# A change to a kernel

A Trainium2 kernel in Tile. Each change is traced through the code before it is run; then its result is given, and at the end why.

## The inputs

From the reference program:

~~~python
kernel_name = 'mk_prb_d1_jaxref_r4_37ef63'
_drawn_inputs = setup_inputs
def setup_inputs(seed: int=0):
    np.random.seed(seed)
    _w = jnp.asarray
    def _L0_attn_setup():
        import jax, jax.numpy as jnp
        import numpy as np
        B, S, E, H = (4, 1024, 256, 16)
        D = E // H
        def _xavier(key, out_f, in_f):
            lim = float(np.sqrt(6.0 / (in_f + out_f)))
            return jax.random.uniform(key, (out_f, in_f), jnp.float32, -lim, lim)
        def _feature_map(t):
            return jax.nn.elu(t) + 1.0
        key = jax.random.key(seed)
        ks = jax.random.split(key, 9)
        x = jax.random.normal(ks[0], (B, S, E), jnp.float32)
        Wq = _xavier(ks[1], E, E)
        Wk = _xavier(ks[2], E, E)
        Wv = _xavier(ks[3], E, E)
        Wo = _xavier(ks[4], E, E)
        bq = jnp.zeros((E,), jnp.float32)
        bk = jnp.zeros((E,), jnp.float32)
        bv = jnp.zeros((E,), jnp.float32)
        bo = jnp.zeros((E,), jnp.float32)
        return {'x': x, 'Wq': Wq, 'bq': bq, 'Wk': Wk, 'bk': bk, 'Wv': Wv, 'bv': bv, 'Wo': Wo, 'bo': bo}
    _L0_attn_in = _L0_attn_setup()
    def _L0_ffn_setup():
        import jax, jax.numpy as jnp
        import numpy as np
        N, T, D = (4, 1024, 256)
        NUM_EXPERTS = 8
        EXPERT_CAP = 2.0
        MLP_RATIO = 4
        HIDDEN = MLP_RATIO * D
        key = jax.random.key(seed)
        k1, k2, k3, k4 = jax.random.split(key, 4)
        x = jax.random.normal(k1, (N, T, D), dtype=jnp.float32)
        gate_w = jax.random.truncated_normal(k2, -2.0, 2.0, (D, NUM_EXPERTS), dtype=jnp.float32) * 0.02
        w1 = jax.random.normal(k3, (NUM_EXPERTS, D, HIDDEN), dtype=jnp.float32) * 0.02
        w2 = jax.random.normal(k4, (NUM_EXPERTS, HIDDEN, D), dtype=jnp.float32) * 0.02
        return {'x': x, 'gate_w': gate_w, 'w1': w1, 'w2': w2}
    _L0_ffn_in = _L0_ffn_setup()
    _d = {'L0_attn_x': _L0_attn_in['x'], 'L0_attn_Wq': _L0_attn_in['Wq'], 'L0_attn_bq': _L0_attn_in['bq'], 'L0_attn_Wk': _L0_attn_in['Wk'], 'L0_attn_bk': _L0_attn_in['bk'], 'L0_attn_Wv': _L0_attn_in['Wv'], 'L0_attn_bv': _L0_attn_in['bv'], 'L0_attn_Wo': _L0_attn_in['Wo'], 'L0_attn_bo': _L0_attn_in['bo'], 'L0_ffn_gate_w': _L0_ffn_in['gate_w'], 'L0_ffn_w1': _L0_ffn_in['w1'], 'L0_ffn_w2': _L0_ffn_in['w2']}
    _x0 = _d['L0_attn_x']
    _d['L0_attn_x'] = jax.random.normal(jax.random.fold_in(jax.random.key(seed), 1), (16, 1024, 256), dtype=_x0.dtype)
    del _x0
    return _d
def setup_inputs(seed=0):
    import zlib
    import numpy as np
    out = dict(_drawn_inputs(seed))
    spreads = {'L0_attn_bq': (0.0, 0.8),
     'L0_attn_bk': (0.0, 0.8),
     'L0_attn_bv': (0.0, 0.1),
     'L0_attn_bo': (0.0, 0.1)}
    factors = {'L0_attn_Wq': 7.54, 'L0_attn_Wk': 4.179}
    for name, (base, spread) in spreads.items():
        noise = np.random.default_rng([zlib.crc32(name.encode()), seed]).standard_normal(out[name].shape)
        drawn = base * np.exp(spread * noise) if base else spread * noise
        out[name] = jnp.asarray(drawn.astype(out[name].dtype))
    for name, factor in factors.items():
        out[name] = (out[name] * factor).astype(out[name].dtype)
    return out
~~~

## The kernel

This version passes the check below. Parts that the changes do not touch are left out, as marked.

~~~python
from contextlib import ExitStack
import concourse.bass as bass
import concourse.tile as tile
from concourse import mybir
from concourse.masks import make_identity
from concourse._compat import with_exitstack
F32 = mybir.dt.float32
BF16 = mybir.dt.bfloat16
U32 = mybir.dt.uint32
AF = mybir.ActivationFunctionType
ALU = mybir.AluOpType
AX = mybir.AxisListType
P = 128
LN_EPS = 1e-5
Z_EPS = 1e-6
HD = 16
CAP = 2.0
@with_exitstack
def tile_linear_attn_expert_choice_moe(
    ctx: ExitStack,
    tc: tile.TileContext,
    x: bass.AP,
# ... lines 23 to 34 left out
):
    nc = tc.nc
    B, S, E = x.shape
    NE = gate_w.shape[1]
    HID = w1.shape[2]
    NJ = S // P
    NC = E // P
    NH = HID // P
    K = int(CAP * S / NE)
    NS = K // P
    NHALF = S // 512
    G0 = 4
    G1 = G0 + (B - G0) // 2
    GROUPS = [range(0, G0), range(G0, G1), range(G1, B)]
    ROWS = [len(g) * NE for g in GROUPS]
    SPAN = [32, 64, 64]
    XR = E + NE
    ROUNDS = K // 8
    const = ctx.enter_context(tc.tile_pool(name="const", bufs=1))
    dram = ctx.enter_context(tc.tile_pool(name="dram", bufs=1, space=bass.MemoryType.DRAM))
    psum = ctx.enter_context(tc.tile_pool(name="psum", bufs=8, space=bass.MemoryType.PSUM))
    wpool = ctx.enter_context(tc.tile_pool(name="wpool", bufs=2))
    kpool = ctx.enter_context(tc.tile_pool(name="kpool", bufs=1))
    gpool = ctx.enter_context(tc.tile_pool(name="gpool", bufs=3))
    def bank(name):
        return psum.tile([P, 512], F32, tag="bank", name=name)
    xg = [dram.tile([S, XR], F32, tag=f"xg{b}", name=f"xg{b}") for b in range(B)]
    acc = [dram.tile([S, E], F32, tag=f"acc{b}", name=f"acc{b}") for b in range(B)]
    xa = [dram.tile([S, E], F32, tag=f"xa{b}", name=f"xa{b}") for b in range(B)]
    ident = const.tile([P, P], F32, name="ident")
    make_identity(nc, ident)
    mask = const.tile([P, P // HD, HD], F32, name="mask")
    nc.gpsimd.memset(mask, 1.0)
    nc.gpsimd.affine_select(
        out=mask, in_=mask, compare_op=ALU.is_ge, fill=0.0, base=0,
        pattern=[[-HD, P // HD], [0, HD]], channel_multiplier=1,
    )
    nc.gpsimd.affine_select(
        out=mask, in_=mask, compare_op=ALU.is_ge, fill=0.0, base=HD - 1,
        pattern=[[HD, P // HD], [0, HD]], channel_multiplier=-1,
    )
    maskf = mask.rearrange("p a b -> p (a b)")
    ones = const.tile([P, P], F32, name="ones")
    nc.gpsimd.memset(ones, 1.0)
    mhalf = const.tile([P, NJ], F32, name="mhalf")
    nc.gpsimd.memset(mhalf, -0.5)
    KG = E + NE
    wq_sb = const.tile([P, NC, E], F32, name="wq_sb")
    wkg_sb = const.tile([P, NC, KG], F32, name="wkg_sb")
    wv_sb = const.tile([P, NC, E], F32, name="wv_sb")
    wo_sb = const.tile([P, NC, E], F32, name="wo_sb")
    bqc = const.tile([P, NC], F32, name="bqc")
    bq_sb = const.tile([P, E], F32, name="bq_sb")
    bk_sb = const.tile([P, KG], F32, name="bk_sb")
    bv_sb = const.tile([P, NC], F32, name="bv_sb")
    bo_sb = const.tile([P, E], F32, name="bo_sb")
    def load_first_weights():
        nc.scalar.dma_start(wkg_sb[:, :, 0:E], wkT.rearrange("(c p) o -> p c o", p=P))
        nc.scalar.dma_start(wkg_sb[:, :, E:KG], gate_w.rearrange("(c p) e -> p c e", p=P))
        nc.gpsimd.memset(bk_sb[:, E:KG], 0.0)
        nc.scalar.dma_start(bk_sb[:, 0:E], bk.partition_broadcast(P))
    def load_other_weights():
        nc.sync.dma_start(wq_sb, wqT.rearrange("(c p) o -> p c o", p=P))
        nc.sync.dma_start(bqc, bq)
        nc.sync.dma_start(wv_sb, wvT.rearrange("(c p) o -> p c o", p=P))
        nc.sync.dma_start(wo_sb, woT.rearrange("(c p) o -> p c o", p=P))
        nc.sync.dma_start(bv_sb, bv.rearrange("(c p) -> p c", p=P))
        nc.sync.dma_start(bo_sb, bo.partition_broadcast(P))
    def add_one():
        nc.gpsimd.tensor_scalar(bk_sb[:, 0:E], bk_sb[:, 0:E], 1.0, None, ALU.add)
    def spread_bq(diag):
        for c in range(NC):
            nc.vector.tensor_scalar(diag[:, c, :], ident, bqc[:, c : c + 1], None, ALU.mult)
        pb = bank("pb")
        nc.tensor.matmul(
            pb[:, 0:E], ones, diag.rearrange("p c f -> p (c f)"), start=True, stop=True
        )
        nc.vector.tensor_scalar(bq_sb, pb[:, 0:E], 1.0, None, ALU.add)
    def load_w1(g, e):
        w1_sb = wpool.tile([P, NC, HID], F32, tag="w1", name=f"w1_{g}_{e}")
        wq4 = w1[e].rearrange("(q c i) f -> q i c f", q=4, c=NC)
        for q in range(4):
            nc.sync.dma_start(w1_sb[32 * q : 32 * q + 32, :, :], wq4[q])
        return w1_sb
    def load_w2(pool, g, e):
        halves = []
        for i in range(2):
            half = pool.tile([P, NH // 2, E], F32, tag=f"w2{i}", name=f"w2{i}_{g}_{e}", bufs=1)
            nc.sync.dma_start(
                half, w2[e].rearrange("(i c p) d -> i p c d", i=2, p=P)[i]
            )
            halves.append(half)
        return halves
    HALF = S // 2
    probs = [
        kpool.tile([P, NJ // 2, 2, SPAN[h]], F32, tag=f"probs{h}", name=f"probs{h}")
        for h in range(3)
    ]
    for h in range(3):
        if SPAN[h] > ROWS[h]:
            nc.gpsimd.memset(probs[h][:, :, :, ROWS[h] :], 0.0)
    idxT = [
        kpool.tile([P, NS, ROWS[h]], U32, tag=f"idxT{h}", name=f"idxT{h}") for h in range(3)
    ]
    def row_of(b):
        h = next(h for h in range(3) if b in GROUPS[h])
        return h, (b - GROUPS[h].start) * NE
    def topk(h):
        r0, at, m = ROWS[h], SPAN[h], 2 * SPAN[h]
        buf = kpool.tile([P, HALF + 2 * K], F32, tag="cur", name=f"cur{h}")
        cur = buf[0:m, 0:HALF]
# ... lines 146 to 153 left out
        idx = kpool.tile([m, K], U32, tag="idx", name=f"idx{h}")
        top = kpool.tile([m, K], F32, tag="top", name=f"top{h}")
# ... lines 156 to 167 left out
        idf = kpool.tile([m, K], F32, tag="idf", name=f"idf{h}")
        nc.vector.tensor_copy(idf, idx)
        bv, bi = buf[0:r0, HALF : HALF + K], buf[0:r0, HALF + K : HALF + 2 * K]
        nc.vector.tensor_copy(bv, top[at : at + r0, ::-1])
        nc.vector.tensor_scalar(bi, idf[at : at + r0, ::-1], float(HALF), None, ALU.add)
        yield
        first = idf[0:r0, :]
        nc.vector.tensor_tensor(bv, top[0:r0, :], bv, ALU.is_ge)
        nc.vector.tensor_tensor(first, first, bi, ALU.subtract)
        yield
        nc.vector.tensor_tensor(first, first, bv, ALU.mult)
        nc.vector.tensor_tensor(first, first, bi, ALU.add)
        yield
        pi = bank(f"pi{h}")
# ... lines 182 to 190 left out
    def advance(gen, n):
        for _ in range(n):
            if gen is not None:
                next(gen, None)
    def index(e, b0, q):
        b = b0 + q // NS
        h, r0 = row_of(b)
        return b, idxT[h][:, q % NS, r0 + e : r0 + e + 1]
    NQ = 2 * NS
    def gather(h, e, b0):
        rows = gpool.tile([P, NQ, XR], F32, tag="rows", name=f"rows{e}_{b0}")
        for q in range(NQ):
            b, ix = index(e, b0, q)
            nc.gpsimd.indirect_dma_start(
                out=rows[:, q, :], out_offset=None, in_=xg[b],
                in_offset=bass.IndirectOffsetOnAxis(ap=ix, axis=0),
            )
        return rows
    def attention(xpool, apool, tpool, zpool, first_units):
        zero = zpool.tile([P, 2 * E], F32, name="zero")
        nc.gpsimd.memset(zero, 0.0)
        class Batch:
            def __init__(self, b):
                self.b = b
        def load_x(t):
            t.x = [
                xpool.tile([P, NJ // 2, E], F32, tag="x", name=f"x{t.b}_{g}", bufs=4)
                for g in range(2)
            ]
            for g in range(2):
                nc.sync.dma_start(
                    t.x[g],
                    x[t.b].rearrange("(j p) d -> p j d", p=P)[:, 4 * g : 4 * g + 4, :],
                )
        def new_stats(t):
            t.st = tpool.tile([P, NJ, 6], F32, tag="st", name=f"st{t.b}")
            t.mv = tpool.tile([P, NJ, 2], F32, tag="mv", name=f"mv{t.b}")
            t.var = tpool.tile([P, NJ], F32, tag="var", name=f"var{t.b}")
            t.rstd = tpool.tile([P, NJ], F32, tag="rstd", name=f"rstd{t.b}")
            t.nm = tpool.tile([P, NJ], F32, tag="nm", name=f"nm{t.b}")
        def moments(t, j):
            nc.vector.bn_stats(out=t.st[:, j, :], in_=t.x[j // 4][:, j % 4, :])
        def deviations(t, js):
            for j in range(js.start, js.stop):
                nc.vector.bn_aggr(out=t.mv[:, j, :], in_=t.st[:, j, :])
            nc.vector.tensor_scalar(t.nm[:, js], t.mv[:, js, 0], -1.0, None, ALU.mult)
            nc.gpsimd.tensor_scalar(t.var[:, js], t.mv[:, js, 1], LN_EPS, None, ALU.add)
            nc.gpsimd.tensor_tensor(t.rstd[:, js], t.var[:, js], mhalf[:, js], ALU.pow)
            nc.gpsimd.tensor_tensor(t.nm[:, js], t.nm[:, js], t.rstd[:, js], ALU.mult)
        def new_xn(t):
            t.xn = xpool.tile([P, NJ, XR], F32, tag="xn", name=f"xn{t.b}", bufs=3)
        def normalize(t, js, shared=False):
            for j in range(js.start, js.stop):
                row, xrow = t.xn[:, j, 0:E], t.x[j // 4][:, j % 4, :]
                if shared and j % 2:
# ... lines 246 to 248 left out
                    )
                else:
                    nc.scalar.activation(
                        row, xrow, AF.Identity,
                        scale=t.rstd[:, j : j + 1], bias=t.nm[:, j : j + 1],
                    )
        def transpose_x(t, g):
            if g == 0:
                t.xnT = xpool.tile([P, NC, S], F32, tag="xnT", name=f"xnT{t.b}")
            for c in range(NC):
                pt = bank(f"xt{t.b}_{g}_{c}")
                for j in range(4):
                    nc.tensor.transpose(
                        pt[:, j * P : (j + 1) * P],
                        t.xn[:, 4 * g + j, c * P : (c + 1) * P],
                        ident,
                    )
                nc.scalar.copy(t.xnT[:, c, g * 512 : (g + 1) * 512], pt)
        def key(t, j):
            if j == 0:
                t.kk = xpool.tile([P, NJ, KG], F32, tag="kk", name=f"kk{t.b}")
            pk = bank(f"pk{t.b}_{j}")
            for d in range(NC):
                nc.tensor.matmul(
                    pk[:, 0:KG], t.xnT[:, d, j * P : (j + 1) * P], wkg_sb[:, d, :],
                    start=(d == 0), stop=(d == NC - 1),
                )
            nc.vector.tensor_tensor(t.kk[:, j, :], pk[:, 0:KG], bk_sb, ALU.add)
        def exp_of(t, name, g, of):
            e = tpool.tile([P, 4, E], F32, tag="e", name=f"{name}e{t.b}_{g}", bufs=3)
            nc.scalar.activation(e, of, AF.Relu, bias=1.0, scale=-1.0)
            nc.scalar.activation(e, e, AF.Exp, scale=-1.0)
            return e
        def elu(of, e):
            nc.vector.tensor_tensor(of, of, e, ALU.max)
        def khalf(t, g):
            return t.kk[:, 4 * g : 4 * g + 4, 0:E]
        def gate_exp(t):
            lg = t.kk[:, :, E:KG]
            t.mx = tpool.tile([P, NJ], F32, tag="mx", name=f"mx{t.b}")
            nc.vector.tensor_reduce(t.mx, lg, AX.X, ALU.max)
            t.ex = tpool.tile([P, NJ, NE], F32, tag="ex", name=f"ex{t.b}")
            nc.vector.tensor_tensor(
                t.ex, lg, t.mx.unsqueeze(2).to_broadcast([P, NJ, NE]), ALU.subtract
            )
            nc.scalar.activation(t.ex, t.ex, AF.Exp)
        def gate(t):
            sm = tpool.tile([P, NJ], F32, tag="sm", name=f"sm{t.b}")
            nc.vector.tensor_reduce(sm, t.ex, AX.X, ALU.add)
            rs = tpool.tile([P, NJ], F32, tag="rs", name=f"rs{t.b}")
# ... lines 299 to 306 left out
            )
            nc.sync.dma_start(xg[t.b].rearrange("(j p) d -> p j d", p=P), t.xn)
        def key_sum(t):
            s4 = tpool.tile([P, 4, E], F32, tag="s4", name=f"s4{t.b}", bufs=1)
            nc.gpsimd.tensor_tensor(s4, t.kk[:, 0:4, 0:E], t.kk[:, 4:8, 0:E], ALU.add)
            nc.gpsimd.tensor_tensor(s4[:, 0:2, :], s4[:, 0:2, :], s4[:, 2:4, :], ALU.add)
            nc.gpsimd.tensor_tensor(s4[:, 0, :], s4[:, 0, :], s4[:, 1, :], ALU.add)
            t.s4 = s4
        def key_sum_all(t):
            ps = bank(f"ps{t.b}")
            nc.tensor.matmul(ps[:, 0:E], ones, t.s4[:, 0, :], start=True, stop=True)
            t.ks = apool.tile([P, E], F32, tag="ks", name=f"ks{t.b}", bufs=2)
            nc.scalar.copy(t.ks, ps[:, 0:E])
        def query(t, g, i):
            if g == 0 and i == 0:
                t.q = [
                    apool.tile([P, 4, E], F32, tag="q", name=f"q{t.b}_{k}", bufs=4)
# ... lines 324 to 339 left out
        def query_keys(t, g):
            qk = tpool.tile([P, 4, E], F32, tag="qk", name=f"qk{t.b}_{g}")
            nc.gpsimd.tensor_tensor(
                qk, t.q[g], t.ks.unsqueeze(1).to_broadcast([P, 4, E]), ALU.mult
            )
            return qk
        def divide(t, g, qk):
            den = tpool.tile([P, 4 * E // HD], F32, tag="den", name=f"den{t.b}_{g}")
            nc.vector.tensor_reduce(
                den, qk.rearrange("p j (h f) -> p (j h) f", f=HD), AX.X, ALU.add
            )
            nc.vector.tensor_scalar(den, den, Z_EPS, None, ALU.add)
            nc.vector.reciprocal(den, den)
            qv = t.q[g].rearrange("p j (h f) -> p (j h) f", f=HD)
            nc.gpsimd.tensor_tensor(
                qv, qv, den.unsqueeze(2).to_broadcast([P, 4 * E // HD, HD]), ALU.mult
            )
        def folded_k(t, c):
            if c == 0:
                t.pg = bank(f"pg{t.b}")
            for j in range(NJ):
                nc.tensor.matmul(
                    t.pg[:, c * E : (c + 1) * E],
                    t.xn[:, j, c * P : (c + 1) * P], t.kk[:, j, 0:E],
                    start=(j == 0), stop=(j == NJ - 1),
                )
            if c == NC - 1:
                t.gt = apool.tile([P, NC, E], F32, tag="gt", name=f"gt{t.b}", bufs=2)
                nc.scalar.copy(t.gt, t.pg.rearrange("p (c d) -> p c d", c=NC))
        def folded_v(t):
# ... lines 370 to 377 left out
            t.kv = apool.tile([P, NC, P], F32, tag="kv", name=f"kv{t.b}", bufs=2)
# ... lines 379 to 387 left out
        def folded_o(t):
            pm = bank(f"pm{t.b}")
            for c in range(NC):
                nc.tensor.matmul(
                    pm[:, c * E : (c + 1) * E], t.kv[:, c, :], wo_sb[:, c, :],
                    start=True, stop=True,
                )
            t.mo = apool.tile([P, NC, E], F32, tag="mo", name=f"mo{t.b}", bufs=2)
            nc.scalar.copy(t.mo, pm.rearrange("p (c d) -> p c d", c=NC))
        def transpose_q(t, g):
            qT = apool.tile([P, NC, 4 * P], F32, tag="qT", name=f"qT{t.b}_{g}", bufs=2)
            for c in range(NC):
                pt = bank(f"qt{t.b}_{g}_{c}")
                for j in range(4):
                    nc.tensor.transpose(
                        pt[:, j * P : (j + 1) * P], t.q[g][:, j, c * P : (c + 1) * P], ident
                    )
                nc.scalar.copy(qT[:, c, :], pt)
            return qT
        def load_residual(t, g):
            if t.b < B - 2:
                xr = apool.tile([P, 4, E], F32, tag="xr", name=f"xr{t.b}_{g}", bufs=2)
            else:
                xr = xpool.tile([P, NJ // 2, E], F32, tag="x", name=f"xr{t.b}_{g}", bufs=4)
            nc.sync.dma_start(
                xr, x[t.b].rearrange("(j p) d -> p j d", p=P)[:, 4 * g : 4 * g + 4, :]
            )
            return xr
# ... lines 416 to 429 left out
        def store_attended(t, g, xr):
            queue = nc.gpsimd if t.b >= B - 2 else nc.sync
            queue.dma_start(
                xa[t.b].rearrange("(j p) d -> p j d", p=P)[:, 4 * g : 4 * g + 4, :], xr
            )
        def clear(t):
            nc.sync.dma_start(
                acc[t.b].rearrange("(p a j) d -> p a (j d)", p=P, j=2),
                zero.unsqueeze(1).to_broadcast([P, NJ // 2, 2 * E]),
            )
        ts = [Batch(b) for b in range(B)]
        every = slice(0, NJ)
        halves = [slice(0, NJ // 2), slice(NJ // 2, NJ)]
        gens, first = {}, {}
        def step(b):
            prev = ts[b - 1] if b > 0 else None
            here = ts[b] if 0 <= b < B else None
            next_ = ts[b + 1] if b + 1 < B else None
            ahead = ts[b + 2] if b + 2 < B else None
            early = b == -1
            def top(n):
                if b >= G0 - 1:
                    advance(gens.get(0), n)
            if b + 3 < B:
                load_x(ts[b + 3])
            elif b + 3 == B:
                first["w1"] = load_w1(*first_units[0][0:2])
                first["w2"] = load_w2(wpool, *first_units[0][0:2])
            if 0 <= b - 1 < B - 2:
                prev.xr = {0: load_residual(prev, 0)}
# ... lines 460 to 486 left out
            if early:
                spread_bq(
                    tpool.tile([P, 4, E], F32, tag="qk", name="diag")[:, 0, :].rearrange(
# ... lines 490 to 502 left out
            if b == B - 1:
                advance(gens[0], 3 * ROUNDS + 4)
                first["rows"] = [gather(*u) for u in first_units]
            if here:
                query(here, 0, 1)
# ... lines 508 to 549 left out
            if b == G0 - 2:
                gens[0] = topk(0)
                next(gens[0])
        load_x(ts[0])
        load_first_weights()
        load_x(ts[1])
        load_other_weights()
        for t in ts[0:2]:
# ... lines 558 to 573 left out
        for b in range(-1, B + 1):
            step(b)
        return first, gens[1]
    ET = mybir.EngineType
    every_engine = {ET.PE, ET.DVE, ET.Activation, ET.Pool, ET.SP}
    units = [(h, e, b) for h in range(3) for e in range(NE) for b in GROUPS[h][::2]]
    with ExitStack() as actx:
        xpool = actx.enter_context(tc.tile_pool(name="xpool", bufs=2))
        apool = actx.enter_context(tc.tile_pool(name="apool", bufs=1))
        tpool = actx.enter_context(tc.tile_pool(name="tpool", bufs=2))
        zpool = actx.enter_context(tc.tile_pool(name="zpool", bufs=1))
        with tc.manual_schedule(engines=every_engine):
            first, second = attention(xpool, apool, tpool, zpool, units[0:2])
    with ExitStack() as fctx:
        fpool = fctx.enter_context(
            tc.tile_pool(name="fpool", bufs=1, reuse_waits="tile")
        )
        spool = fctx.enter_context(tc.tile_pool(name="spool", bufs=1, reuse_waits="tile"))
        hpool = fctx.enter_context(tc.tile_pool(name="hpool", bufs=2, reuse_waits="tile"))
        def quadrants(h, e, b0, rows):
            rq = hpool.tile([P, NQ, 4, E // 4], F32, tag="rq", name=f"rq{e}_{b0}")
            for a in range(4):
                for q in range(4):
                    nc.sync.dma_start(
                        rq[32 * q : 32 * q + 32, :, a, :],
                        rows[32 * a : 32 * a + 32, :, q * (E // 4) : (q + 1) * (E // 4)],
                    )
            return rq
        def transposed(h, e, b0, rq):
            xT = hpool.tile([P, NC, NQ * P], F32, tag="xT", name=f"xT{e}_{b0}")
            for c in range(NC):
                nc.vector.transpose(
                    xT[:, c, :].rearrange("p (s i) -> p s i", i=32),
                    rq.rearrange("p s a d -> p (s a) d")[:, :, 32 * c : 32 * c + 32],
                )
            return xT
        HF, HT = HID // 2, NQ * P // 2
        def weight_sums(h, e, w1_sb):
            a11, a12 = w1_sb[:, 0, 0:HF], w1_sb[:, 1, 0:HF]
            a21, a22 = w1_sb[:, 0, HF:HID], w1_sb[:, 1, HF:HID]
            ws = spool.tile([P, 4, HF], F32, tag="ws", name=f"ws{h}_{e}", bufs=2)
            s1, s2, s3, s4 = (ws[:, i, :] for i in range(4))
            todo = [
                (s1, a21, a22, ALU.add), (s2, s1, a11, ALU.subtract),
                (s3, a11, a21, ALU.subtract), (s4, a12, s2, ALU.subtract),
            ]
            return ws, [lambda t=t: nc.gpsimd.tensor_tensor(*t) for t in todo]
        def token_sums(h, e, b0, xT):
            b11, b12 = xT[:, 0, 0:HT], xT[:, 0, HT : 2 * HT]
            b21, b22 = xT[:, 1, 0:HT], xT[:, 1, HT : 2 * HT]
            ts = hpool.tile([P, 4, HT], F32, tag="ts", name=f"ts{e}_{b0}")
            t1, t2, t3, t4 = (ts[:, i, :] for i in range(4))
            nc.vector.tensor_tensor(t1, b12, b11, ALU.subtract)
            nc.vector.tensor_tensor(t2, b22, t1, ALU.subtract)
            nc.vector.tensor_tensor(t3, b22, b12, ALU.subtract)
            nc.vector.tensor_tensor(t4, b21, t2, ALU.subtract)
            return ts
        ND, EH = NH // 2, E // 2
        def out_weights(w2_sb):
            return [(w[:, :, 0:EH], w[:, :, EH:E]) for w in w2_sb]
        def out_weight_sums(h, e, w2_sb):
            (b11, b12), (b21, b22) = out_weights(w2_sb)
            wt = spool.tile([P, 4, ND, EH], F32, tag="wt", name=f"wt{h}_{e}", bufs=2)
            t1, t2, t3, t4 = (wt[:, i, :, :] for i in range(4))
            todo = [
                (t1, b12, b11, ALU.subtract), (t2, b22, t1, ALU.subtract),
                (t3, b22, b12, ALU.subtract), (t4, b21, t2, ALU.subtract),
            ]
            return wt, [lambda t=t: nc.gpsimd.tensor_tensor(*t) for t in todo]
        def both(t):
            return t.rearrange("p (j t) -> p j t", j=2)
        def gelu(out, in_):
            nc.scalar.activation(out, in_, AF.Gelu_apprx_tanh)
        class Unit:
            def __init__(self, h, e, b0):
                self.h, self.e, self.b0 = h, e, b0
                self.hT = hpool.tile([P, NH, NQ * P], F32, tag="hT", name=f"hT{e}_{b0}", bufs=1)
                self.sums = hpool.tile(
                    [P, 2, ND, HT], F32, tag="sums", name=f"sums{e}_{b0}", bufs=1
                )
            def block(self, i, t, r):
                f = i * ND + 2 * r
                return self.hT[:, f : f + 2, t * HT : (t + 1) * HT]
            def half_sum(self, k, r):
                return self.sums[:, k, 2 * r : 2 * r + 2, :]
            def temp(self, tag, r):
                return hpool.tile([P, 2, HT], F32, tag=tag, name=f"{tag}{self.e}_{self.b0}_{r}")
        def layer1(u, xT, ts, w1_sb, ws, pending, between, slot):
            def product(bk, r, w, x, start):
                for j in range(2):
                    f = 2 * r + j
                    nc.tensor.matmul(
                        bk[:, j * HT : (j + 1) * HT], w[:, f * P : (f + 1) * P], x,
                        start=start and j == 0, stop=True, skip_group_check=True,
                    )
            b11, b21, b22 = xT[:, 0, 0:HT], xT[:, 1, 0:HT], xT[:, 1, HT : 2 * HT]
            a11, a12, a22 = w1_sb[:, 0, 0:HF], w1_sb[:, 1, 0:HF], w1_sb[:, 1, HF:HID]
            s1, s2, s3, s4 = (ws[:, i, :] for i in range(4))
            t1, t2, t3, t4 = (ts[:, i, :] for i in range(4))
            kept = []
            for r in range(NH // 4):
# ... lines 675 to 678 left out
                if r:
                    gelu(c22, c22)
                product(pb, r, s2, t2, True)
                if not r:
                    slot("s1")
                u2 = u.temp("u2", r)
                nc.vector.tensor_tensor(u2, both(pb), p1, ALU.add)
                product(pc, r, s1, t1, True)
                if pending:
                    pending.pop()(between)
                product(pa, r, a12, b21, False)
                gelu(u.block(0, 0, r), both(pa))
                slot(f"s{2 + r}")
                product(pb, r, s3, t3, False)
                u3 = u.temp("u3", r)
                nc.vector.tensor_tensor(u3, both(pb), p1, ALU.add)
                c22 = u.block(1, 1, r)
                nc.vector.tensor_tensor(c22, both(pc), u3, ALU.add)
                kept.append((pb, pc, p1, u2))
            gelu(c22, c22)
            for r, (pb, pc, p1, u2) in enumerate(kept):
                product(pc, r, s4, b22, False)
                c12 = u.block(0, 1, r)
                nc.vector.tensor_tensor(c12, both(pc), u2, ALU.add)
                gelu(c12, c12)
                if r:
                    first_sum(u, 0)
                product(pb, r, a22, t4, False)
                c21 = u.block(1, 0, r)
                nc.vector.tensor_tensor(c21, both(pb), p1, ALU.add)
                gelu(c21, c21)
        def first_sum(u, r):
            nc.vector.tensor_tensor(
                u.half_sum(0, r), u.block(0, 1, r), u.block(1, 1, r), ALU.add
            )
        def second_sum(u, r):
            nc.vector.tensor_tensor(
                u.half_sum(1, r), u.half_sum(0, r), u.block(0, 0, r), ALU.subtract
            )
        def third_sum(u, r):
            nc.vector.tensor_tensor(
                u.block(0, 1, r), u.block(0, 0, r), u.block(0, 1, r), ALU.subtract
            )
        def fourth_sum(u, r):
            nc.gpsimd.tensor_tensor(
                u.half_sum(0, r), u.block(1, 0, r), u.half_sum(1, r), ALU.subtract
            )
        def layer2(u, rows, w2_sb, wt, lay_out_next, slot, more_sums):
            (b11, _), (b21, b22) = out_weights(w2_sb)
            t1, t2, t3, t4 = (wt[:, i, :, :] for i in range(4))
            def hidden(i, t):
                return u.hT[:, i * ND : (i + 1) * ND, t * HT : (t + 1) * HT]
            def product(bk, a, b, start=True):
                for k in range(NS):
                    for c in range(ND):
                        nc.tensor.matmul(
                            bk[:, k * EH : (k + 1) * EH], a[:, c, k * P : (k + 1) * P],
                            b[:, c, :], start=start and k == 0 and c == 0, stop=True,
                            skip_group_check=True,
                        )
            def two(bk):
                return bk[:, 0:E].rearrange("p (k d) -> p k d", k=NS)
            def new(k):
                return bank(f"q{k}{u.e}_{u.b0}")
            def temp(tag):
                return u.temp(tag, "y")[:, 0, :].rearrange("p (k d) -> p k d", k=NS)
            def weigh(y, t, k, cols, in_):
                q = t * NS + k
                nc.scalar.activation(
                    y[:, k, cols], in_, AF.Copy, scale=rows[:, q, E + u.e : E + u.e + 1]
                )
            def scatter(y, t, k):
                b, ix = index(u.e, u.b0, t * NS + k)
                nc.gpsimd.indirect_dma_start(
                    out=acc[b], out_offset=bass.IndirectOffsetOnAxis(ap=ix, axis=0),
                    in_=y[:, k, :], in_offset=None, compute_op=ALU.add,
                )
            y0, y1 = (
                hpool.tile([P, NS, E], F32, tag="y", name=f"y{t}{u.e}_{u.b0}", bufs=4)
                for t in range(2)
            )
            px, pw = new("x"), new("w")
            product(px, hidden(0, 0), b11)
            p1 = temp("p1")
            nc.scalar.copy(p1, two(px))
            first_sum(u, 1)
            product(pw, hidden(1, 1), t4)
            for r in range(2):
                second_sum(u, r)
            pz = new("z")
            product(pz, u.sums[:, 0, :, :], t1)
            for r in range(2):
                third_sum(u, r)
                fourth_sum(u, r)
            lay_out_next()
            py = new("y")
            product(py, u.sums[:, 1, :, :], t2)
            u2 = temp("u2")
            nc.vector.tensor_tensor(u2, two(py), p1, ALU.add)
            pv = new("v")
            product(pv, hidden(0, 1), t3)
            u3 = temp("u3")
            nc.vector.tensor_tensor(u3, two(pv), u2, ALU.add)
            nc.vector.tensor_tensor(y1[:, :, EH:E], two(pz), u3, ALU.add)
            nc.vector.tensor_tensor(y1[:, :, 0:EH], two(pw), u3, ALU.add)
            for k in range(NS):
                weigh(y1, 1, k, slice(0, E), y1[:, k, :])
            scatter(y1, 1, 0)
            if more_sums:
                more_sums()
                scatter(y1, 1, 1)
            product(px, hidden(1, 0), b21, False)
            for k in range(NS):
                weigh(y0, 0, k, slice(0, EH), px[:, k * EH : (k + 1) * EH])
            slot("s4")
            product(pz, u.sums[:, 0, :, :], b22, False)
            nc.vector.tensor_tensor(y0[:, :, EH:E], two(pz), u2, ALU.add)
            def rest(between):
                for k in range(NS):
                    weigh(y0, 0, k, slice(EH, E), y0[:, k, EH:E])
                scatter(y0, 0, 0)
                if not more_sums:
                    scatter(y1, 1, 1)
                between()
                scatter(y0, 0, 1)
            return rest
        QT = 4
        NU, LAST = len(units), 4 * QT
        class Finish:
            def __init__(self):
                self.todo = [
                    (b, slice(j, j + 2))
                    for h, e, b0 in units if e == NE - 1
                    for b in (b0 + 1, b0) for j in range(0, NJ, 2)
                ]
                self.x, self.a, self.s = {}, {}, {}
            def part(self, t, p):
                b, j = self.todo[p]
                return t[b].rearrange("(p j) d -> p j d", p=P)[:, j, :]
            def load_x(self, p):
                self.x[p] = fpool.tile([P, 2, E], F32, tag="fx", name=f"fx{p}", bufs=8)
                nc.sync.dma_start(self.x[p], self.part(xa, p))
            def load_a(self, p):
                self.a[p] = hpool.tile([P, 2, E], F32, tag="fa", name=f"fa{p}", bufs=8)
                nc.sync.dma_start(self.a[p], self.part(acc, p))
            def parts_of(self, tiles, n):
                return [
                    t.rearrange("p a b -> p (a b)")[:, 2 * E * k : 2 * E * (k + 1)]
                    .rearrange("p (j d) -> p j d", d=E)
                    for t in tiles for k in range(n)
                ]
            def load_last_x(self):
                def tile(pool, tag, shape, bufs):
                    return pool.tile(shape, F32, tag=tag, name=f"fx_{tag}", bufs=bufs)
                four, two = [P, 4, 2 * E], [P, 4, E]
                parts = self.parts_of([tile(spool, "wt", four, 2)], 4)
                parts += self.parts_of([tile(wpool, f"w2{k}", two, 1) for k in range(2)], 2)
                parts += self.parts_of(
                    [tile(wpool, "w1", four, 2), tile(spool, "ws", four, 2)], 4
                )
                for p, t in enumerate(parts, len(self.todo) - LAST):
                    self.x[p] = t
                    nc.sync.dma_start(t, self.part(xa, p))
            def load_last_a(self):
                tiles = [
                    hpool.tile([P, 4, E], F32, tag=tag, name=f"fa_{tag}{k}")
                    for k, tag in enumerate(("rq", "rq", "xT", "ts"))
                ]
                for p, t in enumerate(self.parts_of(tiles, 2), len(self.todo) - 2 * QT):
                    self.a[p] = t
                    nc.sync.dma_start(t, self.part(acc, p))
            def cast(self, p):
                self.s[p] = hpool.tile([P, 2, E], BF16, tag="fb", name=f"fb{p}", bufs=5)
                nc.scalar.copy(self.s[p], self.a[p])
            def bias(self, p, engine=nc.vector):
                t = self.x[p]
                engine.tensor_tensor(
                    t, t, bo_sb.unsqueeze(1).to_broadcast([P, 2, E]), ALU.add
                )
            def add(self, p):
                nc.vector.tensor_tensor(self.x[p], self.x[p], self.s[p], ALU.add)
                nc.sync.dma_start(self.part(out, p), self.x[p])
        def plan():
            done, at = Finish(), {}
            def put(n, place, step, *args):
                at.setdefault((n, place), []).append(lambda: step(*args))
            of = [[p for p, (b, _) in enumerate(done.todo) if b in g] for g in GROUPS]
            ends = [max(n for n, u in enumerate(units) if u[0] == h) + 2 for h in range(3)]
            for k, p in enumerate(of[0]):
                n = ends[0] + k
                put(n - 1, "first", done.load_x, p)
                put(n - 1, "first", done.load_a, p)
                put(n, "s2", done.cast, p)
                put(n, "s2", done.bias, p)
                put(n, "s3", done.add, p)
            for k, p in enumerate(of[1]):
                n = ends[1] + k // 2
                put(n - 1, "first", done.load_x, p)
                put(n - 1, "first", done.load_a, p)
                put(n, "s2", done.cast, p)
                put(n, "s1" if k % 2 == 0 else "s2", done.bias, p)
                put(n, "s3" if k % 2 == 0 else "s4", done.add, p)
            first, second, third = (of[2][i * 2 * QT : (i + 1) * 2 * QT] for i in range(3))
            assert len(of[2]) == 6 * QT
            for k, p in enumerate(first):
                put(NU - 5, "first", done.load_x, p)
                put(NU - 4, f"s{1 + k // 2}", done.bias, p)
                put(NU - 2, "middle", done.load_a, p)
                put(NU - 1, ("s1", "s2", "s3", "lay")[k // 2], done.cast, p)
            put(NU - 3, "first", done.load_last_x)
            for k, p in enumerate(second):
                put(NU - 2, f"s{1 + k // 2}", done.bias, p)
                put(NU - 1, "middle", done.load_a, p)
            for k, p in enumerate(third):
                put(NU - 2 + k // 4, "gpsimd", done.bias, p, nc.gpsimd)
            places = ["s2", "s2", "s3", "s3", "lay", "lay", "lay", "lay"]
            for p, place in zip(first, places):
                put(NU - 1, place, done.add, p)
            return at, done, second, third
        def run(gen, first):
            sets = list(dict.fromkeys((h, e) for h, e, _ in units))
            w1s, w2s = {0: first["w1"]}, {0: first["w2"]}
            wss, wts = {}, {}
            rows = dict(enumerate(first["rows"]))
            def sums_of(i):
                wts[i], more = out_weight_sums(*sets[i], w2s[i])
                wss[i], todo = weight_sums(*sets[i], w1s[i])
                return todo + more
            sums = sums_of(0)
            for s in sums:
                s()
            sums = []
            def add_sums(n):
                for _ in range(n):
                    if sums:
                        sums.pop(0)()
            rq = {n: quadrants(*units[n], rows[n]) for n in range(2)}
            xT = transposed(*units[0], rq.pop(0))
            ts = token_sums(*units[0], xT)
            pending, gens = [], [gen]
            at, done, nearly, last = plan()
            rounds = [
                {"s1": 2, "s2": 2, "s3": 2, "s4": 2}, {"s1": 2, "s2": 1, "s3": 1, "s4": 2}, {}
            ]
            for n, (h, e, b0) in enumerate(units):
                i = sets.index((h, e))
                begins = not n or units[n - 1][0:2] != (h, e)
                final = n + 1 == NU
                def slot(place):
                    for step in at.pop((n, place), []):
                        step()
                    advance(gens[-1], rounds[h].get(place, 0))
                if begins and i + 1 < len(sets):
                    w1s[i + 1] = load_w1(*sets[i + 1])
                    if n:
                        w2s[i + 1] = load_w2(fpool if i % 2 == 0 else wpool, *sets[i + 1])
                def between():
                    add_sums(2)
                    if n + 2 < NU:
                        rows[n + 2] = gather(*units[n + 2])
                    slot("gpsimd")
                if not n:
                    between()
                if n and units[n - 1][0] == 0 and h == 1:
                    gens.append(topk(2))
                slot("first")
                u = Unit(h, e, b0)
                layer1(u, xT, ts, w1s[i], wss[i], pending, between, slot)
                if n + 2 < NU:
                    rq[n + 2] = quadrants(*units[n + 2], rows[n + 2])
                if not n:
                    w2s[1] = load_w2(fpool, *sets[1])
                slot("middle")
                if begins and i + 1 < len(sets):
                    sums += sums_of(i + 1)
                following = {}
                def lay_out_next():
                    if final:
                        slot("lay")
                        for p in nearly[0:QT]:
                            done.cast(p)
                    else:
                        following["xT"] = transposed(*units[n + 1], rq.pop(n + 1))
                        following["ts"] = token_sums(*units[n + 1], following["xT"])
                pending.append(
                    layer2(
                        u, rows[n], w2s[i], wts[i], lay_out_next, slot,
                        None if final else lambda: add_sums(2),
                    )
                )
                del rows[n]
                if not final:
                    xT, ts = following["xT"], following["ts"]
            pending.pop()(lambda: None)
            done.load_last_a()
            for k, p in enumerate(nearly):
                if k >= QT:
                    done.cast(p)
                done.add(p)
            for p in last:
                done.cast(p)
                done.add(p)
            assert not at
        with tc.manual_schedule(engines=every_engine):
            run(second, first)
def kernel(
    L0_attn_x, L0_attn_Wq, L0_attn_bq, L0_attn_Wk, L0_attn_bk, L0_attn_Wv, L0_attn_bv,
    L0_attn_Wo, L0_attn_bo, L0_ffn_gate_w, L0_ffn_w1, L0_ffn_w2,
):
    import numpy as _np
    import concourse.bacc as _bacc
    import concourse.tile as _tile
    from concourse import mybir as _mybir
    from concourse.bass_utils import run_bass_kernel_spmd as _run
    laid = {
        "x": L0_attn_x,
        "wqT": _np.asarray(L0_attn_Wq).T,
        "bq": _np.asarray(L0_attn_bq).reshape(-1, P).T,
        "wkT": _np.asarray(L0_attn_Wk).T,
        "bk": L0_attn_bk,
        "wvT": _np.asarray(L0_attn_Wv).T,
        "bv": L0_attn_bv,
        "woT": _np.asarray(L0_attn_Wo).T,
        "bo": L0_attn_bo,
        "gate_w": L0_ffn_gate_w,
        "w1": L0_ffn_w1,
        "w2": L0_ffn_w2,
    }
    nc = _bacc.Bacc("TRN2", target_bir_lowering=False, num_devices=1)
    arrays, args = {}, []
    for name, v in laid.items():
        a = _np.ascontiguousarray(v)
        arrays[f"in_{name}_dram"] = a
        args.append(
            nc.dram_tensor(
                f"in_{name}_dram", a.shape, _mybir.dt.from_np(a.dtype), kind="ExternalInput"
            ).ap()
        )
    shape = arrays["in_x_dram"].shape
    args.append(nc.dram_tensor("out_dram", shape, _mybir.dt.float32, kind="ExternalOutput").ap())
    with _tile.TileContext(nc) as tc:
        tile_linear_attn_expert_choice_moe(tc, *args)
    r = _run(nc, [arrays], core_ids=[0])
    return r.results[0]["out_dram"]
~~~

## The check

Each version is built for the chip and then run in the instruction-level simulator with its race detector on. The run must end, and the outputs must be finite and agree with the reference within bounds. A version can fail by a data race, a semaphore race, a deadlock, NaN or inf, wrong values, a read of memory that it has not written, or a refusal by the build. The simulator fills memory that was never written with NaN and refuses most reads of bytes that still belong to an earlier tile. Tile gives a tile its slot at its first write; tiles of one tag take their slots in the order in which the code first writes them, while other ready work may be reordered; a deadlock over slots is found when the kernel is built.

## Change 1, to the kernel above

~~~diff
--- before.py
+++ after.py
@@ -850,50 +850,54 @@
             def cast(self, p):
                 self.s[p] = hpool.tile([P, 2, E], BF16, tag="fb", name=f"fb{p}", bufs=5)
                 nc.scalar.copy(self.s[p], self.a[p])
-            def bias(self, p, engine=nc.vector):
+            def bias(self, p):
                 t = self.x[p]
-                engine.tensor_tensor(
+                nc.vector.tensor_tensor(
                     t, t, bo_sb.unsqueeze(1).to_broadcast([P, 2, E]), ALU.add
                 )
             def add(self, p):
                 nc.vector.tensor_tensor(self.x[p], self.x[p], self.s[p], ALU.add)
-                nc.sync.dma_start(self.part(out, p), self.x[p])
+            def store(self, ps):
+                for p in ps:
+                    nc.sync.dma_start(self.part(out, p), self.x[p])
         def plan():
             done, at = Finish(), {}
             def put(n, place, step, *args):
                 at.setdefault((n, place), []).append(lambda: step(*args))
             of = [[p for p, (b, _) in enumerate(done.todo) if b in g] for g in GROUPS]
             ends = [max(n for n, u in enumerate(units) if u[0] == h) + 2 for h in range(3)]
-            for k, p in enumerate(of[0]):
-                n = ends[0] + k
+            for k, p in enumerate(of[0] + of[1]):
+                n, place = ends[0] + k, "s2"
+                if k >= len(of[0]):
+                    k -= len(of[0])
+                    n = ends[1] + k
+                    if n > NU - 6:
+                        n, place = n - (NU - 5) + ends[1] + 2, "s4"
                 put(n - 1, "first", done.load_x, p)
                 put(n - 1, "first", done.load_a, p)
-                put(n, "s2", done.cast, p)
-                put(n, "s2", done.bias, p)
-                put(n, "s3", done.add, p)
-            for k, p in enumerate(of[1]):
-                n = ends[1] + k // 2
-                put(n - 1, "first", done.load_x, p)
-                put(n - 1, "first", done.load_a, p)
-                put(n, "s2", done.cast, p)
-                put(n, "s1" if k % 2 == 0 else "s2", done.bias, p)
-                put(n, "s3" if k % 2 == 0 else "s4", done.add, p)
+                put(n - 1, "s4", done.cast, p)
+                put(n, place, done.bias, p)
+                put(n, place, done.add, p)
+                put(n, place, done.store, [p])
             first, second, third = (of[2][i * 2 * QT : (i + 1) * 2 * QT] for i in range(3))
             assert len(of[2]) == 6 * QT
             for k, p in enumerate(first):
-                put(NU - 5, "first", done.load_x, p)
-                put(NU - 4, f"s{1 + k // 2}", done.bias, p)
+                put(NU - 6, "first", done.load_x, p)
+                put(NU - 5 + k // 4, "s2" if k % 4 < 2 else "s4", done.bias, p)
                 put(NU - 2, "middle", done.load_a, p)
                 put(NU - 1, ("s1", "s2", "s3", "lay")[k // 2], done.cast, p)
             put(NU - 3, "first", done.load_last_x)
-            for k, p in enumerate(second):
-                put(NU - 2, f"s{1 + k // 2}", done.bias, p)
+            for p in second:
                 put(NU - 1, "middle", done.load_a, p)
-            for k, p in enumerate(third):
-                put(NU - 2 + k // 4, "gpsimd", done.bias, p, nc.gpsimd)
-            places = ["s2", "s2", "s3", "s3", "lay", "lay", "lay", "lay"]
-            for p, place in zip(first, places):
+            places = [(NU - 3, "s4")] * 3 + [
+                (NU - 2, place) for place in ("s1", "s1", "s2", "s2", "s3", "s4", "s4")
+            ] + [(NU - 1, "s1")] + [(NU, "end")] * 5
+            for p, (n, place) in zip(second + third, places):
+                put(n, place, done.bias, p)
+            for k, p in enumerate(first):
+                place = "s2" if k < 2 else "s3" if k < 4 else "lay"
                 put(NU - 1, place, done.add, p)
+                put(NU - 1, place, done.store, [p])
             return at, done, second, third
         def run(gen, first):
             sets = list(dict.fromkeys((h, e) for h, e, _ in units))
@@ -918,7 +922,7 @@
             pending, gens = [], [gen]
             at, done, nearly, last = plan()
             rounds = [
-                {"s1": 2, "s2": 2, "s3": 2, "s4": 2}, {"s1": 2, "s2": 1, "s3": 1, "s4": 2}, {}
+                {"s1": 2, "s2": 2, "s3": 2, "s4": 2}, {"s1": 2, "s3": 2, "s4": 2}, {}
             ]
             for n, (h, e, b0) in enumerate(units):
                 i = sets.index((h, e))
@@ -936,7 +940,6 @@
                     add_sums(2)
                     if n + 2 < NU:
                         rows[n + 2] = gather(*units[n + 2])
-                    slot("gpsimd")
                 if not n:
                     between()
                 if n and units[n - 1][0] == 0 and h == 1:
@@ -970,14 +973,18 @@
                 if not final:
                     xT, ts = following["xT"], following["ts"]
             pending.pop()(lambda: None)
-            done.load_last_a()
             for k, p in enumerate(nearly):
                 if k >= QT:
                     done.cast(p)
                 done.add(p)
+                done.store([p])
+            for step in at.pop((NU, "end")):
+                step()
+            done.load_last_a()
             for p in last:
                 done.cast(p)
                 done.add(p)
+                done.store([p])
             assert not at
         with tc.manual_schedule(engines=every_engine):
             run(second, first)
~~~

### Trace

1. The diff, hunk by hunk.
 - `bias` loses its engine argument and is always `nc.vector`. It touches the `x[p]` tiles and `bo_sb`.
 - `add` loses its DMA. The new `store(ps)` issues `nc.sync.dma_start(self.part(out, p), self.x[p])`.
 - `plan`, groups 0 and 1: one loop over `of[0] + of[1]`, one part per unit, with the overflow folded back to "s4". Tags fx (bufs=8), fa (8), fb (5).
 - `plan`, group 2: the loads of `first` move from NU-5 to NU-6. Biases of `first`, `second` and `third` are re-placed, and a place `(NU, "end")` is added.
 - `rounds[1]` becomes s1 2, s3 2, s4 2.
 - `slot("gpsimd")` is removed from `between`.
 - The tail gains stores and the "end" steps, and `load_last_a` moves after `nearly`.

2. Constants. B=16, S=1024, NE=8, so G0=4, G1=10, and the groups are 0-3, 4-9, 10-15. The units number 8·2 + 8·3 + 8·3 = 64, so NU=64. The last units are 15, 39 and 63, giving `ends` = 17, 41, 65. Each batch has 4 parts, so `of[0]` has 16 (p 0-15), `of[1]` has 24 (p 16-39) and `of[2]` has 24 (p 40-63). The assert on 6·QT = 24 holds.

3. The joined loop. For k=0: n=17, loads at (16, "first"), cast (16, "s4"), bias, add and store (17, "s2"). For k=15: n=32. For group 1, n = 41+k, and `if n > NU - 6` means n > 58. So k=0..17 keep n=41..58. k=18 has n=59, mapped to 59-59+43 = 43 at "s4"; k=23 maps to 48. Does each step come after what it reads? Yes: load at n-1 "first", cast at n-1 "s4", add at n. `put` binds `step` and `args` per call, so reassigning `k` does no harm.

4. Is acc complete when it is loaded? p=0 is batch 1, from unit 14, whose `rest` runs in layer1 of unit 15; the load is at 16. For group 1, k=0 is batch 5 of unit 37, loaded at unit 40. The folded k=18 is batch 9 of unit 39, whose `rest` is popped in layer1 of unit 40; its load is at unit 42. The scatter precedes the load in program order, on the same `acc[b]` tile. Closed.

5. fb slots (5). At (43, "s4") the list runs: cast of k=3, then bias, add and store of k=18, then cast of k=19. At most three fb tiles are live there. In unit 63, "s1" casts two, "s2" casts two then adds two, "s3" the same, and "lay" casts two, then adds four; then `nearly[0:QT]` casts four. The peak is four. Closed by bufs=5.

6. fa slots (8). Group 1's last cast is k=17 at (57, "s4"). The eight `load_a` of `first` are at (62, "middle"), with all slots free. The eight of `second` at (63, "middle") wait for casts on ScalarE, up to those at "lay". Those casts read fa tiles already loaded, and no SP instruction behind the waiting loads feeds them. No cycle here.

7. fx slots (8), early range. From 42 to 47 each "first" makes one normal and one folded load, and each is stored one unit later, so about four are live. The last folded store is (48, "s4"). Afterwards one tile is loaded per unit and stored in the next at "s2". No pressure before unit 58.

8. fx slots at unit 58. The lines are `for k, p in enumerate(first): put(NU - 6, "first", done.load_x, p)`: eight loads, p=40..47, at (58, "first"). Which fx tiles are still held? k=16 (n=57) was stored at (57, "s2"). k=17, p=33, has n=58, and 58 > 58 is false, so it is not folded: its load is at (57, "first") and its bias, add and store are at (58, "s2"). At (58, "first") seven slots are free or being freed by stores already issued, and one belongs to p=33.

9. Can the eighth load proceed? p=47 needs the slot of p=33, whose last reader is `nc.sync.dma_start(self.part(out, p), self.x[p])` at (58, "s2"). `slot("first")` runs before `layer1`, and `slot("s2")` is called inside it. Both are issued by `nc.sync`. The whole part runs under `tc.manual_schedule(engines=every_engine)`, and `every_engine` contains `ET.SP`, so SP takes these in program order. The Trainium skill on DMA states that a semaphore wait for a DMA happens on the issuing sequencer before dispatch. So SP stops at the load of p=47, waiting for a store that SP has yet to issue behind it. That is a cycle on one queue.

10. Does something else free a slot? All eight fx slots are needed by p=40..47, whose own stores come in unit 63. fx is allocated nowhere else; the tiles of `load_last_x` use wt, w20, w21, w1 and ws. Free-list or rotation makes no difference, since eight new tiles plus p=33 are nine claims on eight slots. In the code before the change, group 1 ended at n = 41+11 = 52 and the eight loads came at unit 59, so no tile was held. The one-unit shift to NU-6 together with n reaching 58 makes the overlap.

11. Could the store be placed ahead of the load? Only if SP's order were free; first writes within a tag stay in order, and the store could otherwise become ready through the vector work of unit 58. The printed manual schedule over SP argues against it.

12. The other moved steps. `places` has 3+7+1+5 = 16 entries for 16 parts. `load_last_x` at (61, "first") creates `x[48..63]` in order; the first bias on them is (61, "s4"). The tiles take slots of set 22 (w2 of even sets is in wpool; set 23 is in fpool), last used by unit 60. `(NU, "end")` is popped before `last` is added, so each of those parts has its bias. Every add precedes its store.

13. The "gpsimd" steps and their `put` calls vanish together, so `assert not at` has nothing left over. `bias` on VectorE takes two fp32 SBUF operands, legal there. `rounds[1]` still totals 6 per unit (2+2+2 against 2+1+1+2), so `topk(2)` keeps its count; its body is partly left out.

14. Tail: `nearly` is cast for k ≥ 4, added and stored; fb is recycled with each add. `load_last_a` takes rq, xT and ts slots of finished units. No cycle there.

15. Weighing. Values, order of reads and operand rules hold in the printed lines. The one fault is at (58, "first"): the eighth `load_x` on the sync queue waits for the slot of p=33, whose store is behind it on that queue. It does not depend on timing. The forecast is a deadlock, most likely found as a slot cycle when the kernel is built; the remaining doubt is whether SP's order is really fixed.

Verdict before the run: it deadlocks (chance of passing: 12 in 100).

### Result

The version deadlocked.

~~~text
DeadlockException: Deadlock detected!
Tile fx47_17104 (needed by I-17105, InstDMACopy from kernel.py::820) is waiting for a slot of tag 'fx' of pool 'fpool' (bufs=8); all of that tag's slots are held by fx33_16872, fx40_17090, fx41_17092, fx42_17094, fx43_17096, fx44_17098, fx45_17100, fx46_17102.
If the tiles on a line above must be live at the same time, raise bufs= for their tag or give some of them another tag.
  line 1026, in kernel: with _tile.TileContext(nc) as tc:
~~~

## Trying a fix

Steps 8 to 10 found this fault: `fx47_17104` is the eighth load of `first`, and `fx33_16872` is p=33, whose bound `if n > NU - 6:` leaves it at unit 58. The repair must fold that part too, keeping `bufs=8` and the loads at NU-6.

~~~diff
--- before.py
+++ after.py
@@ -872,5 +872,5 @@
                     k -= len(of[0])
                     n = ends[1] + k
-                    if n > NU - 6:
+                    if n >= NU - 6:
                         n, place = n - (NU - 5) + ends[1] + 2, "s4"
                 put(n - 1, "first", done.load_x, p)
~~~

p=33 now maps to 58-59+43 = 42 at "s4", with its loads at (41, "first"). It is a part of batch 9, whose last scatters come in unit 40. The last unfolded part, p=32, is stored at (57, "s2"), so all eight slots can free before the loads of unit 58. The extra early part keeps fb and fa within three or four live tiles. The remaining risk is a second cycle in the last units, but the counts there close. Chance of passing: 88 in 100.

The patched version passed the check.

The run confirms that folding k=17 ends the deadlock for the check; the patched version was not run on a chip. The patch cures the fault and gives up the one-part-per-unit spread for p=33: unit 42 now takes two parts.

"The repair must fold that part too" is too strong: issuing its store before the burst would also do. "whose last scatters come in unit 40" is false: batch 9 is scattered as `y1`, within unit 39's `layer2`.

## Why change 1 failed

When every slot of a tag is held, a new tile must wait until the last use of a tile that holds one is done, and a queue held in program order cannot reach a use that stands behind the waiting load. The slot rule comes from the message and the check's terms, the order from `manual_schedule` over `ET.SP`. Before the change, each earlier store of the tag was issued units ahead of the burst of eight loads.

On a chip. The build stops while the instructions are being ordered, so no program exists and nothing reaches a chip.

The trace in hindsight. The forecast of a deadlock was right, and steps 8 to 10 decided it; they hold.

The result settles the doubt left open in step 11, whether the store could be moved ahead of the load: it was not. Step 11 had rested on a reading of the manual schedule. In step 13 the body of `topk` is partly left out, so the unchanged total of 6 rests on the printed dictionaries.

The patched version keeps the other moved steps, and k=18 to 23 stay where the trace put them. Only k=17 moves, so the double loads of step 7 begin at unit 41. The pass bears out the orders in steps 4 to 7 and 12 to 14 for that version, as far as the simulator's check reaches. It tests no single hunk alone.

To carry over. When a change moves the loads or the last uses of a tag's tiles, count the tiles that still hold slots at each load. Where a load must wait for one of them, neither the last use of that tile nor anything which that use waits for may stand behind the load on the load's own ordered queue. A use on another queue may come later in the code, as the casts of step 6 do. Include the boundary case of any `>` test.
